# A change to a kernel

A Trainium2 kernel in Tile for eight cores. Each change is traced through the code before it is run; then its result is given, and at the end why.

## The inputs

From the reference program:

~~~python
kernel_name = 'mk_prb_d1_jaxref_r4_5be171'
~~~

The reference program's inputs, by name, type and shape, before any split over the cores:

~~~text
L0_attn_x: bfloat16 [8, 512, 256]
L0_attn_WQ: bfloat16 [256, 256]
L0_attn_WK: bfloat16 [256, 256]
L0_attn_WV: bfloat16 [256, 256]
L0_attn_WO: bfloat16 [256, 256]
L0_ffn_Wq: bfloat16 [16, 256, 64]
L0_ffn_Wk: bfloat16 [16, 256, 64]
L0_ffn_Wv: bfloat16 [16, 8, 256, 64]
L0_ffn_Wo: bfloat16 [16, 8, 64, 256]
L0_ffn_Wsel_v: bfloat16 [16, 8, 256]
L0_ffn_Wsel_o: bfloat16 [16, 8, 256]
L0_ffn_ln1_g: bfloat16 [256]
L0_ffn_ln1_b: bfloat16 [256]
L0_ffn_ln2_g: bfloat16 [256]
L0_ffn_ln2_b: bfloat16 [256]
L0_ffn_W1: bfloat16 [256, 1024]
L0_ffn_b1: bfloat16 [1024]
L0_ffn_W2: bfloat16 [1024, 256]
L0_ffn_b2: bfloat16 [256]
~~~

## The kernel

This version passes the check below.

~~~python
import numpy as np
import concourse.bass as bass
import concourse.tile as tile
from concourse import mybir
from concourse.masks import make_identity
FP32 = mybir.dt.float32
BF16 = mybir.dt.bfloat16
ACT = mybir.ActivationFunctionType
ALU = mybir.AluOpType
AX = mybir.AxisListType
SHIFT = 16.0
def input_shard_spec():
    return {"L0_attn_x": (("core_a", "core_b", "hbm"), None, None)}
def _rope_tables():
    half = 16
    inv = 10000.0 ** (-np.arange(half, dtype=np.float64) / half)
    ang = np.arange(512, dtype=np.float64)[None, :] * inv[:, None]
    cos = np.tile(np.cos(ang), (8, 1)).astype(np.float32)
    sin = np.tile(np.sin(ang), (8, 1)).astype(np.float32)
    return cos, sin
def kernel(tc, ins, outs):
    nc = tc.nc
    out = outs[0]
    x_d = ins["L0_attn_x"]
    cos_np, sin_np = _rope_tables()
    cos_d = nc.inline_tensor(cos_np, name="rope_cos")
    sin_d = nc.inline_tensor(sin_np, name="rope_sin")
    from contextlib import ExitStack
    with ExitStack() as es:
        def sb(name, bufs=1):
            return es.enter_context(tc.sbuf_pool(name=name, bufs=bufs))
        const = sb("const")
        wts = sb("wts")
        act = sb("act")
        wvp = sb("wvp", 6)
        wop = sb("wop", 3)
        gbp = sb("gbp", 4)
        work = sb("work", 2)
        ypool = sb("ypool", 2)
        vpool = sb("vpool", 5)
        ppool = sb("ppool", 2)
        small = sb("small", 4)
        dram = es.enter_context(tc.tile_pool(name="dram", bufs=1, space=bass.MemoryType.DRAM))
        early_es = ExitStack()
        early = early_es.enter_context(tc.sbuf_pool(name="early", bufs=1))
        early2 = early_es.enter_context(tc.sbuf_pool(name="early2", bufs=2))
        psA = es.enter_context(tc.psum_pool(name="psA", bufs=1))
        ps2 = es.enter_context(tc.psum_pool(name="ps2", bufs=2))
        def ld(out_, in_):
            return nc.sync.dma_start(out=out_, in_=in_)
        ident = const.tile([128, 128], BF16, name="ident")
        make_identity(nc, ident[:])
        ones = const.tile([128, 64], BF16, name="ones")
        nc.gpsimd.memset(ones[:], 1.0)
        tie = const.tile([128, 16, 8], FP32, name="tie")
        for e in range(8):
            nc.gpsimd.memset(tie[:, :, e], -1e-6 * e)
        epsb = const.tile([128, 1], FP32, name="epsb")
        nc.gpsimd.memset(epsb[:], 1e-5)
        shb = const.tile([128, 1], FP32, name="shb")
        nc.gpsimd.memset(shb[:], -SHIFT)
        nc.scalar.preload_act_table_set("natural_log_exp_and_others")
        xs = act.tile([128, 4, 256], BF16, name="xs")
        ld(xs[:], x_d[0].rearrange("(t p) d -> p t d", p=128))
        wsel = wts.tile([128, 2, 256], BF16, name="wsel")
        ld(wsel[:, 0, :], ins["L0_ffn_Wsel_v"].rearrange("h e d -> (h e) d"))
        ld(wsel[:, 1, :], ins["L0_ffn_Wsel_o"].rearrange("h e d -> (h e) d"))
        wk = early.tile([128, 16, 2, 64], BF16, name="wk")
        wq = early.tile([128, 16, 2, 64], BF16, name="wq")
        wqr = early.tile([128, 2, 4, 256], BF16, name="wqr")
        wkr = early.tile([128, 2, 4, 256], BF16, name="wkr")
        def load_qk_w(w_, n_):
            ld(w_[:].rearrange("a h j p -> a h (j p)"),
               ins[n_].rearrange("h (a j) p -> a h (j p)", j=2))
        def perm_qk_w(copy, wr, w_):
            for part in range(2):
                copy(wr[:, :, part, :].rearrange("a j (h i) -> a j h i", h=16),
                     w_[:, :, :, 16 * part:16 * part + 16].rearrange("a h j i -> a j h i"))
            copy(wr[:, :, 2:4, :].rearrange("a j c m -> a j (c m)").rearrange("a j (h i) -> a j h i", h=16),
                 w_[:, :, :, 32:64].rearrange("a h j i -> a j h i"))
        cos = const.tile([128, 512], BF16, name="cos")
        sin = const.tile([128, 512], BF16, name="sin")
        nc.gpsimd.dma_start(out=cos[:], in_=cos_d[:])
        nc.gpsimd.dma_start(out=sin[:], in_=sin_d[:])
        wv_t = {}
        def load_wv(h):
            t = wvp.tile([128, 8, 128], BF16, name="wv")
            ld(t[:], ins["L0_ffn_Wv"][h].rearrange("e (a j) p -> a e (j p)", j=2))
            wv_t[h] = t
        load_qk_w(wk, "L0_ffn_Wk")
        load_wv(0)
        load_wv(1)
        load_qk_w(wq, "L0_ffn_Wq")
        w1q = wts.tile([128, 2, 256], BF16, name="w1q")
        w1k = wts.tile([128, 2, 256], BF16, name="w1k")
        w1v = wts.tile([128, 2, 256], BF16, name="w1v")
        for w_, n_ in ((w1q, "L0_attn_WQ"), (w1k, "L0_attn_WK"), (w1v, "L0_attn_WV")):
            ld(w_[:], ins[n_].rearrange("(a j) c -> a j c", j=2))
        w1o = wts.tile([128, 4, 256], BF16, name="w1o")
        nc.gpsimd.memset(w1o[:], 0.0)
        wo_src = ins["L0_attn_WO"].rearrange("(g i r) c -> i r g c", g=4, i=4, r=16)
        for i in range(4):
            ld(w1o[32 * i:32 * i + 16, :, :], wo_src[i])
        w1qp = wts.tile([128, 2, 16, 32], BF16, name="w1qp")
        w1kp = wts.tile([128, 2, 16, 32], BF16, name="w1kp")
        for wp, w_ in ((w1qp, w1q), (w1kp, w1k)):
            nc.gpsimd.memset(wp[:], 0.0)
        load_wv(2)
        load_wv(3)
        V1 = act.tile([128, 4, 16, 32], BF16, name="V1")
        nc.gpsimd.memset(V1[:], 0.0)
        man = tc.manual_schedule(engines={mybir.EngineType.PE, mybir.EngineType.Activation, mybir.EngineType.DVE,
                                          mybir.EngineType.Pool})
        man.__enter__()
        def ln_stats(src_ap):
            st = small.tile([128, 6], FP32, name="bst")
            nc.vector.bn_stats(out=st[:], in_=src_ap)
            mv = small.tile([128, 2], FP32, name="bmv")
            nc.vector.bn_aggr(out=mv[:], in_=st[:])
            lg = small.tile([128, 1], FP32, name="blg")
            nc.scalar.activation(out=lg[:], in_=mv[:, 1:2], func=ACT.Ln, bias=epsb[:])
            rs = small.tile([128, 1], FP32, name="brs")
            nc.scalar.activation(out=rs[:], in_=lg[:], func=ACT.Exp, scale=-0.5)
            return mv, rs
        xn = act.tile([128, 4, 256], FP32, name="xn")
        xT = act.tile([128, 2, 512], BF16, name="xT")
        xTl = act.tile([128, 2, 512], BF16, name="xTl")
        wselT = wts.tile([128, 2, 256], BF16, name="wselT")
        pw = ps2.tile([128, 2, 256], BF16, name="Y")
        for g in range(2):
            for j in range(2):
                nc.tensor.transpose(pw[:, j, 128 * g:128 * g + 128], wsel[:, g, j::2], ident[:])
        nc.vector.tensor_copy(wselT[:], pw[:])
        for t in range(4):
            mv, rs = ln_stats(xs[:, t, :])
            nc.vector.tensor_scalar(out=xn[:, t, :], in0=xs[:, t, :], scalar1=mv[:, 0:1], scalar2=rs[:],
                                    op0=ALU.subtract, op1=ALU.mult)
            xhi = work.tile([128, 256], BF16, name="xhi")
            xlo = work.tile([128, 256], BF16, name="xlo")
            nc.vector.tensor_copy(xhi[:], xn[:, t, :])
            nc.vector.tensor_sub(xlo[:], xn[:, t, :], xhi[:])
            pt = ps2.tile([128, 2, 2, 128], BF16, name="S")
            for k, src in ((0, xhi), (1, xlo)):
                for j in range(2):
                    nc.tensor.transpose(pt[:, k, j, :], src[:, j::2], ident[:])
            nc.vector.tensor_copy(xT[:, :, 128 * t:128 * t + 128], pt[:, 0])
            nc.scalar.copy(xTl[:, :, 128 * t:128 * t + 128], pt[:, 1])
        gv = act.tile([128, 4, 128], FP32, name="gv")
        go = act.tile([128, 4, 128], BF16, name="go")
        logit = [act.tile([128, 4, 16, 8], FP32, name=f"logit{g}") for g in range(2)]
        def gate(g, dst):
            l4 = logit[g][:].rearrange("p t h e -> p (t h) e")
            lf = logit[g][:].rearrange("p t h e -> p (t h e)")
            m1 = early.tile([128, 64, 1], FP32, name="gm1")
            nc.vector.reduce_max(m1[:], l4, axis=AX.X)
            k1 = early.tile([128, 64, 8], FP32, name="gk1")
            nc.vector.tensor_tensor(k1[:], l4, m1[:].to_broadcast([128, 64, 8]), op=ALU.is_ge)
            nc.vector.scalar_tensor_tensor(k1[:], k1[:], -1e30, l4, op0=ALU.mult, op1=ALU.add)
            m2 = early.tile([128, 64, 1], FP32, name="gm2")
            nc.vector.reduce_max(m2[:], k1[:], axis=AX.X)
            k2 = early.tile([128, 64, 8], FP32, name="gk2")
            nc.vector.tensor_tensor(k2[:], l4, m2[:].to_broadcast([128, 64, 8]), op=ALU.is_ge)
            ex = early.tile([128, 512], FP32, name="gex")
            nc.scalar.activation(out=ex[:], in_=lf, func=ACT.Exp, scale=-1.0)
            nc.gpsimd.tensor_scalar(out=ex[:], in0=ex[:], scalar1=1e18, scalar2=None, op0=ALU.min)
            nc.scalar.activation(out=ex[:], in_=ex[:], func=ACT.Ln, bias=1.0)
            nc.scalar.activation(out=ex[:], in_=ex[:], func=ACT.Exp, scale=-1.0)
            nc.vector.tensor_mul(dst[:].rearrange("p t e -> p (t e)"), ex[:], k2[:].rearrange("p h e -> p (h e)"))
        for t in range(4):
            pl = ps2.tile([128, 2, 16, 8], FP32, name="S")
            ts = slice(128 * t, 128 * t + 128)
            n = 0
            for src in (xT, xTl):
                for j in range(2):
                    nc.tensor.matmul(pl[:].rearrange("p a h e -> p (a h e)"), src[:, j, ts], wselT[:, j, :],
                                     start=(n == 0), stop=(n == 3))
                    n += 1
            nc.vector.tensor_add(logit[0][:, t], pl[:, 0], tie[:])
            nc.vector.tensor_add(logit[1][:, t], pl[:, 1], tie[:])
        gate(0, gv)
        goT = act.tile([128, 512], BF16, name="goT")
        goT_d = dram.tile([128, 512], BF16, name="goT_d")
        def go_transpose():
            pg = ps2.tile([128, 512], BF16, name="S")
            for t in range(4):
                nc.tensor.transpose(pg[:, 128 * t:128 * t + 128], go[:, t, :], ident[:])
            nc.scalar.copy(goT[:], pg[:])
            ld(goT_d[:], goT[:])
        vts = {}
        ygs = {}
        def v_half(c, t, hh):
            if t == 0 and hh == 0:
                vts[c] = vpool.tile([128, 4, 2, 64], BF16, name="vt")
            vt = vts[c]
            ts = slice(128 * t, 128 * t + 128)
            if hh == 0:
                ygs[c] = ypool.tile([128, 2, 512], BF16, name="yg")
            yg = ygs[c]
            h = 2 * c + hh
            y = ps2.tile([128, 512], FP32, name="Y")
            for j in range(2):
                nc.tensor.matmul(y[:], xT[:, j, ts], wv_t[h][:, :, 64 * j:64 * j + 64],
                                 start=(j == 0), stop=(j == 1))
            nc.vector.tensor_tensor(
                yg[:, hh, :].rearrange("p (e q) -> p e q", e=8), y[:].rearrange("p (e q) -> p e q", e=8),
                gv[:, t, 8 * h:8 * h + 8].unsqueeze(2).to_broadcast([128, 8, 64]), op=ALU.mult)
            if hh == 1:
                a1 = ypool.tile([128, 2, 256], BF16, name="a1")
                nc.vector.tensor_add(a1[:], yg[:, :, 0:256], yg[:, :, 256:512])
                a2 = ypool.tile([128, 2, 128], BF16, name="a2")
                nc.vector.tensor_add(a2[:], a1[:, :, 0:128], a1[:, :, 128:256])
                nc.vector.tensor_add(vt[:, t], a2[:, :, 0:64], a2[:, :, 64:128])
        def v_unit(c, t):
            v_half(c, t, 0)
            v_half(c, t, 1)
        qk_d = [dram.tile([16, 64, 512], BF16, name=f"qk_d{i}") for i in range(2)]
        kq = act.tile([128, 16, 512], BF16, name="kq")
        kT = kq[:, 0:8, :]
        qT = kq[:, 8:16, :]
        flip = [0]
        def proj_bank():
            flip[0] = (flip[0] + 1) % 4
            if flip[0] < 2:
                return ps2.tile([128, 512], FP32, name="S")
            return psA.tile([128, 512], FP32, name="PV" if flip[0] == 2 else "SM")
        def proj(lhs, rhs, dst):
            pp = proj_bank()
            for j in range(2):
                nc.tensor.matmul(pp[:], lhs(j), rhs(j), start=(j == 0), stop=(j == 1))
            nc.scalar.copy(dst, pp[:])
        def rot(w_, a, part):
            e = early2.tile([128, 512], BF16, name=f"ro{part}")
            proj(lambda j: w_[:, j, part, 128 * a:128 * a + 128], lambda j: xT[:, j, :], e[:])
            return e
        def rope(qi, a, A, B):
            for eng, out_, ca, cb, op, r0 in ((nc.vector, "ra", cos, sin, "sub", 0), (nc.gpsimd, "rb", sin, cos, "add", 16)):
                r = early2.tile([128, 512], BF16, name=out_)
                t2 = early2.tile([128, 512], BF16, name="t" + out_)
                eng.tensor_mul(r[:], A[:], ca[:])
                eng.tensor_mul(t2[:], B[:], cb[:])
                (eng.tensor_sub if op == "sub" else eng.tensor_add)(r[:], r[:], t2[:])
                ld(qk_d[qi][8 * a:8 * a + 8, r0:r0 + 16, :], r[:])
        def pas(qi, w_, a2):
            e = early2.tile([128, 512], BF16, name="pas")
            proj(lambda j: w_[:, j, 2 + a2 // 2, 128 * (a2 % 2):128 * (a2 % 2) + 128], lambda j: xT[:, j, :], e[:])
            ld(qk_d[qi][4 * a2:4 * a2 + 4, 32:64, :], e[:])
        perm_qk_w(nc.scalar.copy, wkr, wk)
        perm_qk_w(nc.gpsimd.tensor_copy, wqr, wq)
        for wp, w_ in ((w1qp, w1q), (w1kp, w1k)):
            nc.gpsimd.tensor_copy(wp[:, :, :, 0:16], w_[:].rearrange("a j (h r) -> a j h r", h=16))
        vq = [(c, t) for c in range(3) for t in range(4)]
        def next_v():
            if vq:
                v_unit(*vq.pop(0))
        for a in range(2):
            for qi, w_, dstT in ((1, wkr, kT), (0, wqr, qT)):
                dv = qk_d[qi][:].rearrange("(c h) p s -> (h p) c s", h=2)
                A = rot(w_, a, 0)
                B = rot(w_, a, 1)
                next_v()
                pas(qi, w_, 2 * a)
                pas(qi, w_, 2 * a + 1)
                rope(qi, a, A, B)
                next_v()
                ld(dstT[:, 4 * a:4 * a + 4, :], dv[:, 4 * a:4 * a + 4, :])
        load_wv(4)
        load_wv(5)
        QT1 = act.tile([128, 4, 512], BF16, name="QT1")
        KT1 = act.tile([128, 4, 512], BF16, name="KT1")
        o1T = act.tile([128, 4, 512], BF16, name="o1T")
        gate(1, go)
        for g in range(4):
            for dst, wp in ((KT1, w1kp), (QT1, w1qp)):
                proj(lambda j: wp[:, j, 4 * g:4 * g + 4, :], lambda j: xT[:, j, :], dst[:, g, :])
            if g == 1:
                next_v()
        for t in range(4):
            pp = proj_bank()
            for j in range(2):
                nc.tensor.matmul(pp[:, 0:256], xT[:, j, 128 * t:128 * t + 128], w1v[:, j, :],
                                 start=(j == 0), stop=(j == 1))
            nc.scalar.copy(V1[:, t, :, 0:16], pp[:, 0:256].rearrange("p (h r) -> p h r", h=16))
        go_transpose()
        early_es.close()
        late = es.enter_context(tc.sbuf_pool(name="late", bufs=1, reuse_waits="tile"))
        ogpool = es.enter_context(tc.sbuf_pool(name="ogpool", bufs=4, reuse_waits="tile"))
        def softmax_norm(pv, sm, dst):
            L = work.tile([128, 512], FP32, name="L")
            nc.scalar.activation(out=L[:], in_=sm[:], func=ACT.Ln)
            nc.scalar.activation(out=L[:], in_=L[:], func=ACT.Exp, scale=-1.0)
            nc.vector.tensor_mul(dst, pv[:], L[:])
        Ps = {}
        def s_unit(c, t):
            if t == 0:
                Ps[c] = ppool.tile([128, 2, 4, 512], BF16, name="P", tag="P")
            P = Ps[c]
            ss = []
            for hh in range(2):
                s_ = ps2.tile([128, 512], FP32, name="S")
                nc.tensor.matmul(s_[:], kT[64 * hh:64 * hh + 64, c, 128 * t:128 * t + 128],
                                 qT[64 * hh:64 * hh + 64, c, :], start=True, stop=True)
                ss.append(s_)
            for hh in range(2):
                nc.scalar.activation(out=P[:, hh, t, :], in_=ss[hh][:], func=ACT.Exp, scale=0.125, bias=shb[:])
        oTs = {}
        def pv_unit(c):
            P, vt = Ps[c], vts[c]
            pv = psA.tile([128, 512], FP32, name="PV")
            sm = psA.tile([128, 512], FP32, name="SM")
            for t in range(4):
                for hh in range(2):
                    nc.tensor.matmul(sm[64 * hh:64 * hh + 64, :], ones[:], P[:, hh, t, :],
                                     start=(t == 0), stop=(t == 3))
            for t in range(4):
                for hh in range(2):
                    nc.tensor.matmul(pv[64 * hh:64 * hh + 64, :], vt[:, t, hh, :], P[:, hh, t, :],
                                     start=(t == 0), stop=(t == 3))
            oT = work.tile([128, 512], BF16, name="oT")
            softmax_norm(pv, sm, oT[:])
            oTs[c] = oT
        ogs = {}
        def og_unit(c, eh, es_):
            if (c, eh) not in ogs:
                ogs[c, eh] = ogpool.tile([128, 4, 512], BF16, name="og")
            og = ogs[c, eh]
            for e in es_:
                eng = nc.gpsimd if e >= (2 if c < 7 else 3) else nc.vector
                eng.tensor_mul(og[:, e, :], oTs[c][:], wos[c][1][eh][:, e, :])
        accs = []
        def o_unit(c, eh, ts_=range(4)):
            og, wo = ogs[c, eh], wos[c][0]
            if not accs:
                accs.extend(psA.tile([128, 2, 256], FP32, name=f"acc{i}") for i in range(2))
            for t in ts_:
                for e in range(4):
                    nc.tensor.matmul(accs[t // 2][:, t % 2, :], og[:, e, 128 * t:128 * t + 128],
                                     wo[:, 4 * eh + e, :],
                                     start=(c == 0 and eh == 0 and e == 0 and t % 2 == 0),
                                     stop=(c == 7 and eh == 1 and e == 3), skip_group_check=True)
        wos = {}
        def load_wo(c):
            wo = wop.tile([128, 8, 256], BF16, name="wo")
            for hh in range(2):
                ld(wo[64 * hh:64 * hh + 64], ins["L0_ffn_Wo"][2 * c + hh].rearrange("e p d -> p e d"))
            gbs = []
            for eh in range(2):
                gb = gbp.tile([128, 4, 512], BF16, name="gb")
                for hh in range(2):
                    h = 2 * c + hh
                    ld(gb[64 * hh:64 * hh + 64].rearrange("p e s -> p (e s)"),
                       goT_d[8 * h + 4 * eh:8 * h + 4 * eh + 4, :].rearrange("e s -> (e s)").unsqueeze(0)
                       .to_broadcast([64, 2048]))
                gbs.append(gb)
            wos[c] = (wo, gbs)
        P1s = {}
        def mha_s(g, t):
            n0 = 128 * t
            P1 = late.tile([128, 4, 512 - n0], BF16, name=f"P1{t}")
            P1s[g, t] = P1
            for i0 in (0, 2):
                ss = []
                for i in (i0, i0 + 1):
                    s_ = ps2.tile([128, 512], FP32, name="S")
                    nc.tensor.matmul(s_[:, n0:], KT1[32 * i:32 * i + 32, g, n0:n0 + 128],
                                     QT1[32 * i:32 * i + 32, g, n0:], start=True, stop=True)
                    ss.append(s_)
                for i in (i0, i0 + 1):
                    nc.scalar.activation(out=P1[:, i, :], in_=ss[i - i0][:, n0:], func=ACT.Exp, scale=0.25)
            nc.gpsimd.affine_select(out=P1[:, :, 0:128], in_=P1[:, :, 0:128],
                                    pattern=[[0, 4], [1, 128]], compare_op=ALU.is_ge, fill=0.0, base=0,
                                    channel_multiplier=-1)
        def mha_pv(g):
            pv = psA.tile([128, 512], FP32, name="PV")
            sm = psA.tile([128, 512], FP32, name="SM")
            for t in range(4):
                n0 = 128 * t
                for dst in (sm, pv):
                    for i in range(4):
                        lhs = ones[:, 0:32] if dst is sm else V1[:, t, 4 * g + i, :]
                        nc.tensor.matmul(dst[32 * i:32 * i + 32, n0:], lhs, P1s[g, t][:, i, :],
                                         start=(t == 0), stop=(t == 3), skip_group_check=True,
                                         tile_position=(0, 32 * i))
            softmax_norm(pv, sm, o1T[:, g, :])
        resb = act.tile([128, 4, 256], FP32, name="resb")
        lnb = {}
        for n_ in ("ln1_g", "ln1_b", "ln2_g", "ln2_b", "b2"):
            lnb[n_] = const.tile([128, 256], BF16, name=f"bc_{n_}")
        brow = const.tile([12, 128], BF16, name="brow")
        bcol = const.tile([128, 12], FP32, name="bcol")
        w1 = late.tile([128, 2, 1024], BF16, name="w1")
        w2 = late.tile([128, 8, 256], BF16, name="w2")
        def load_late():
            for n_, tb in lnb.items():
                ld(tb[:], ins["L0_ffn_" + n_][:].unsqueeze(0).to_broadcast([128, 256]))
            ld(w1[:], ins["L0_ffn_W1"].rearrange("(a j) f -> a j f", j=2))
            ld(w2[:], ins["L0_ffn_W2"].rearrange("(k a) d -> a k d", a=128))
            ld(brow[0:8, :], ins["L0_ffn_b1"].rearrange("(k a) -> k a", a=128))
            for n_, r0 in (("ln1_g", 8), ("ln1_b", 10)):
                src = ins["L0_ffn_" + n_].rearrange("(a j) -> j a", j=2)
                for j in range(2):
                    with nc.allow_non_contiguous_dma("tiny"):
                        ld(brow[r0 + j:r0 + j + 1, :], src[j:j + 1, :])
        def mha_out(t):
            pp = ps2.tile([128, 512], FP32, name="Y")
            for g in range(4):
                nc.tensor.matmul(pp[:, 0:256], o1T[:, g, 128 * t:128 * t + 128], w1o[:, g, :],
                                 start=(g == 0), stop=(g == 3))
            nc.vector.tensor_add(resb[:, t, :], pp[:, 0:256], xs[:, t, :])
            nc.gpsimd.tensor_add(resb[:, t, :], resb[:, t, :], lnb["ln2_b"][:])
        load_wo(0)
        for t in range(4):
            s_unit(0, t)
            next_v()
        load_wv(6)
        load_wv(7)
        load_late()
        mq = []
        for g in range(4):
            mq += [(mha_s, (g, t)) for t in range(4)] + [(mha_pv, (g,))]
        mq += [(mha_out, (t,)) for t in range(4)]
        def next_m():
            if mq:
                f, a_ = mq.pop(0)
                f(*a_)
        for c in range(8):
            if 0 < c and c + 3 < 8:
                load_wv(2 * c + 6)
                load_wv(2 * c + 7)
            if c < 7:
                load_wo(c + 1)
            pv_unit(c)
            for t in range(4):
                if c < 5:
                    v_half(c + 3, t, 0)
                if c > 0:
                    o_unit(c - 1, t // 2, [2 * (t % 2)])
                next_m()
                if c < 5:
                    v_half(c + 3, t, 1)
                if c > 0:
                    o_unit(c - 1, t // 2, [2 * (t % 2) + 1])
                if c < 7:
                    s_unit(c + 1, t)
                og_unit(c, t // 2, (2, 0) if t % 2 == 0 else (3, 1))
        pb = ps2.tile([128, 12], BF16, name="S")
        nc.tensor.transpose(pb[:], brow[:], ident[0:12, 0:12])
        nc.vector.tensor_copy(bcol[:], pb[:])
        srcb = act.tile([128, 4, 256], FP32, name="srcb")
        zT = act.tile([128, 2, 512], BF16, name="zT")
        hT = ppool.tile([128, 8, 512], BF16, name="hT", tag="P")
        yo = act.tile([128, 4, 256], BF16, name="yo")
        def ln1_unit(t):
            u = work.tile([128, 256], FP32, name="u")
            nc.vector.tensor_add(u[:], accs[t // 2][:, t % 2, :], xn[:, t, :])
            mv, rs = ln_stats(u[:])
            z = work.tile([128, 256], FP32, name="z")
            zb = work.tile([128, 256], BF16, name="zb")
            nc.vector.tensor_scalar(out=zb[:], in0=u[:], scalar1=mv[:, 0:1], scalar2=rs[:],
                                    op0=ALU.subtract, op1=ALU.mult)
            pt = ps2.tile([128, 2, 128], BF16, name="S")
            for j in range(2):
                nc.tensor.transpose(pt[:, j, :], zb[:, j::2], ident[:])
            for j in range(2):
                nc.scalar.activation(out=zT[:, j, 128 * t:128 * t + 128], in_=pt[:, j, :], func=ACT.Identity,
                                     scale=bcol[:, 8 + j:9 + j], bias=bcol[:, 10 + j:11 + j])
            nc.gpsimd.tensor_scalar(out=z[:], in0=u[:], scalar1=mv[:, 0:1], scalar2=rs[:],
                                    op0=ALU.subtract, op1=ALU.mult)
            nc.gpsimd.tensor_mul(z[:], z[:], lnb["ln1_g"][:])
            nc.gpsimd.tensor_add(z[:], z[:], lnb["ln1_b"][:])
            nc.gpsimd.tensor_add(srcb[:, t, :], z[:], lnb["b2"][:])
        def w1_unit(k, half):
            pp = ps2.tile([128, 512], FP32, name="Y")
            hs = slice(256 * half, 256 * half + 256)
            for j in range(2):
                nc.tensor.matmul(pp[:, 0:256], w1[:, j, 128 * k:128 * k + 128], zT[:, j, hs],
                                 start=(j == 0), stop=(j == 1))
            if k % 2 == 0:
                nc.scalar.activation(out=hT[:, k, hs], in_=pp[:, 0:256], func=ACT.Relu, bias=bcol[:, k:k + 1])
            else:
                nc.vector.tensor_scalar(out=hT[:, k, hs], in0=pp[:, 0:256], scalar1=bcol[:, k:k + 1], scalar2=0.0,
                                        op0=ALU.add, op1=ALU.max)
        def w2_unit(t):
            pp = ps2.tile([128, 512], FP32, name="S")
            for k in range(8):
                nc.tensor.matmul(pp[:, 0:256], hT[:, k, 128 * t:128 * t + 128], w2[:, k, :],
                                 start=(k == 0), stop=(k == 7))
            u = work.tile([128, 256], FP32, name="u")
            nc.vector.tensor_add(u[:], pp[:, 0:256], srcb[:, t, :])
            mv, rs = ln_stats(u[:])
            w = work.tile([128, 256], FP32, name="z")
            nc.vector.scalar_tensor_tensor(w[:], u[:], mv[:, 0:1], lnb["ln2_g"][:], op0=ALU.subtract, op1=ALU.mult)
            nc.vector.scalar_tensor_tensor(yo[:, t, :], w[:], rs[:], resb[:, t, :], op0=ALU.mult, op1=ALU.add)
        o_unit(7, 0)
        o_unit(7, 1, [0, 1])
        ln1_unit(0)
        ln1_unit(1)
        o_unit(7, 1, [2, 3])
        ln1_unit(2)
        ln1_unit(3)
        for half in range(2):
            for k in range(8):
                w1_unit(k, half)
            for t in (2 * half, 2 * half + 1):
                w2_unit(t)
        man.__exit__(None, None, None)
        every = kq[:].rearrange("p (r k) s -> p r (k s)", k=2)
        with tc.collective(replica_groups=[list(range(8))], shared_outs=[every], sems=1) as cc:
            (recv,) = cc.sems
            inc = cc.remote_dma_broadcast_einops(every, yo[:].rearrange("p t d -> p (t d)"), remote_sem=recv,
                                                 repeat="R p f -> S p R f")
            cc.wait_inc(recv, inc, acquire=[every])
        ev = every.rearrange("p r (t d) -> p r t d", t=4)
        for r in range(8):
            ld(out[r].rearrange("(t p) d -> p t d", p=128), ev[:, r])
~~~

## The check

Each version is built for the chip and then run in the instruction-level simulator with its race detector on. The run must end, and the outputs must be finite and agree with the reference within bounds. A version can fail by a data race, a semaphore race, a deadlock, NaN or inf, wrong values, a read of memory that it has not written, or a refusal by the build. The simulator fills memory that was never written with NaN and refuses most reads of bytes that still belong to an earlier tile. Tile gives a tile its slot at its first write; tiles of one tag take their slots in the order in which the code first writes them, while other ready work may be reordered; a deadlock over slots is found when the kernel is built.

## Change 1, to the kernel above

~~~diff
--- before.py
+++ after.py
@@ -112,15 +112,16 @@
         man = tc.manual_schedule(engines={mybir.EngineType.PE, mybir.EngineType.Activation, mybir.EngineType.DVE,
                                           mybir.EngineType.Pool})
         man.__enter__()
-        def ln_stats(src_ap):
-            st = small.tile([128, 6], FP32, name="bst")
-            nc.vector.bn_stats(out=st[:], in_=src_ap)
-            mv = small.tile([128, 2], FP32, name="bmv")
-            nc.vector.bn_aggr(out=mv[:], in_=st[:])
-            lg = small.tile([128, 1], FP32, name="blg")
-            nc.scalar.activation(out=lg[:], in_=mv[:, 1:2], func=ACT.Ln, bias=epsb[:])
-            rs = small.tile([128, 1], FP32, name="brs")
-            nc.scalar.activation(out=rs[:], in_=lg[:], func=ACT.Exp, scale=-0.5)
+        def ln_stats(src_aps):
+            n = len(src_aps)
+            mv = small.tile([128, n, 2], FP32, name="bmv")
+            for i, ap in enumerate(src_aps):
+                st = small.tile([128, 6], FP32, name="bst")
+                nc.vector.bn_stats(out=st[:], in_=ap)
+                nc.vector.bn_aggr(out=mv[:, i, :], in_=st[:])
+            rs = small.tile([128, n], FP32, name="brs")
+            nc.scalar.activation(out=rs[:], in_=mv[:, :, 1], func=ACT.Ln, bias=epsb[:])
+            nc.scalar.activation(out=rs[:], in_=rs[:], func=ACT.Exp, scale=-0.5)
             return mv, rs
         xn = act.tile([128, 4, 256], FP32, name="xn")
         xT = act.tile([128, 2, 512], BF16, name="xT")
@@ -130,29 +131,43 @@
         for g in range(2):
             for j in range(2):
                 nc.tensor.transpose(pw[:, j, 128 * g:128 * g + 128], wsel[:, g, j::2], ident[:])
-        nc.vector.tensor_copy(wselT[:], pw[:])
+        mv0, rs0 = ln_stats([xs[:, t, :] for t in range(4)])
+        xhis = []
+        xlos = []
         for t in range(4):
-            mv, rs = ln_stats(xs[:, t, :])
-            nc.vector.tensor_scalar(out=xn[:, t, :], in0=xs[:, t, :], scalar1=mv[:, 0:1], scalar2=rs[:],
+            nc.vector.tensor_scalar(out=xn[:, t, :], in0=xs[:, t, :], scalar1=mv0[:, t, 0:1], scalar2=rs0[:, t:t + 1],
                                     op0=ALU.subtract, op1=ALU.mult)
-            xhi = work.tile([128, 256], BF16, name="xhi")
-            xlo = work.tile([128, 256], BF16, name="xlo")
-            nc.vector.tensor_copy(xhi[:], xn[:, t, :])
-            nc.vector.tensor_sub(xlo[:], xn[:, t, :], xhi[:])
-            pt = ps2.tile([128, 2, 2, 128], BF16, name="S")
-            for k, src in ((0, xhi), (1, xlo)):
-                for j in range(2):
-                    nc.tensor.transpose(pt[:, k, j, :], src[:, j::2], ident[:])
-            nc.vector.tensor_copy(xT[:, :, 128 * t:128 * t + 128], pt[:, 0])
-            nc.scalar.copy(xTl[:, :, 128 * t:128 * t + 128], pt[:, 1])
+            xhi = early2.tile([128, 256], BF16, name="xhi")
+            nc.scalar.copy(xhi[:], xn[:, t, :])
+            xhis.append(xhi)
+            if t > 0:
+                xlo = early2.tile([128, 256], BF16, name="xlo")
+                nc.vector.tensor_sub(xlo[:], xn[:, t - 1, :], xhis[t - 1][:])
+                xlos.append(xlo)
+            if t == 3:
+                xlo = early2.tile([128, 256], BF16, name="xlo")
+                nc.vector.tensor_sub(xlo[:], xn[:, t, :], xhis[t][:])
+                xlos.append(xlo)
+            if t == 1:
+                nc.vector.tensor_copy(wselT[:], pw[:])
+            for tt in ([t - 1] if t > 0 else []) + ([3] if t == 3 else []):
+                pt = ps2.tile([128, 2, 2, 128], BF16, name="S")
+                for k, src in ((0, xhis[tt]), (1, xlos[tt])):
+                    for j in range(2):
+                        nc.tensor.transpose(pt[:, k, j, :], src[:, j::2], ident[:])
+                nc.vector.tensor_copy(xT[:, :, 128 * tt:128 * tt + 128], pt[:, 0])
+                nc.scalar.copy(xTl[:, :, 128 * tt:128 * tt + 128], pt[:, 1])
         gv = act.tile([128, 4, 128], FP32, name="gv")
         go = act.tile([128, 4, 128], BF16, name="go")
         logit = [act.tile([128, 4, 16, 8], FP32, name=f"logit{g}") for g in range(2)]
         def gate(g, dst):
             l4 = logit[g][:].rearrange("p t h e -> p (t h) e")
             lf = logit[g][:].rearrange("p t h e -> p (t h e)")
+            ex = early.tile([128, 512], FP32, name="gex")
+            nc.scalar.activation(out=ex[:], in_=lf, func=ACT.Exp, scale=-1.0)
             m1 = early.tile([128, 64, 1], FP32, name="gm1")
             nc.vector.reduce_max(m1[:], l4, axis=AX.X)
+            nc.vector.tensor_scalar(out=ex[:], in0=ex[:], scalar1=1e18, scalar2=None, op0=ALU.min)
             k1 = early.tile([128, 64, 8], FP32, name="gk1")
             nc.vector.tensor_tensor(k1[:], l4, m1[:].to_broadcast([128, 64, 8]), op=ALU.is_ge)
             nc.vector.scalar_tensor_tensor(k1[:], k1[:], -1e30, l4, op0=ALU.mult, op1=ALU.add)
@@ -160,9 +175,6 @@
             nc.vector.reduce_max(m2[:], k1[:], axis=AX.X)
             k2 = early.tile([128, 64, 8], FP32, name="gk2")
             nc.vector.tensor_tensor(k2[:], l4, m2[:].to_broadcast([128, 64, 8]), op=ALU.is_ge)
-            ex = early.tile([128, 512], FP32, name="gex")
-            nc.scalar.activation(out=ex[:], in_=lf, func=ACT.Exp, scale=-1.0)
-            nc.gpsimd.tensor_scalar(out=ex[:], in0=ex[:], scalar1=1e18, scalar2=None, op0=ALU.min)
             nc.scalar.activation(out=ex[:], in_=ex[:], func=ACT.Ln, bias=1.0)
             nc.scalar.activation(out=ex[:], in_=ex[:], func=ACT.Exp, scale=-1.0)
             nc.vector.tensor_mul(dst[:].rearrange("p t e -> p (t e)"), ex[:], k2[:].rearrange("p h e -> p (h e)"))
@@ -176,8 +188,8 @@
                                      start=(n == 0), stop=(n == 3))
                     n += 1
             nc.vector.tensor_add(logit[0][:, t], pl[:, 0], tie[:])
-            nc.vector.tensor_add(logit[1][:, t], pl[:, 1], tie[:])
-        gate(0, gv)
+            nc.scalar.copy(logit[1][:, t], pl[:, 1])
+            nc.gpsimd.tensor_add(logit[1][:, t], logit[1][:, t], tie[:])
         goT = act.tile([128, 512], BF16, name="goT")
         goT_d = dram.tile([128, 512], BF16, name="goT_d")
         def go_transpose():
@@ -248,6 +260,7 @@
         perm_qk_w(nc.gpsimd.tensor_copy, wqr, wq)
         for wp, w_ in ((w1qp, w1q), (w1kp, w1k)):
             nc.gpsimd.tensor_copy(wp[:, :, :, 0:16], w_[:].rearrange("a j (h r) -> a j h r", h=16))
+        gate(0, gv)
         vq = [(c, t) for c in range(3) for t in range(4)]
         def next_v():
             if vq:
@@ -257,11 +270,13 @@
                 dv = qk_d[qi][:].rearrange("(c h) p s -> (h p) c s", h=2)
                 A = rot(w_, a, 0)
                 B = rot(w_, a, 1)
-                next_v()
+                if (a, qi) != (0, 1):
+                    next_v()
                 pas(qi, w_, 2 * a)
                 pas(qi, w_, 2 * a + 1)
+                if (a, qi) != (0, 1):
+                    next_v()
                 rope(qi, a, A, B)
-                next_v()
                 ld(dstT[:, 4 * a:4 * a + 4, :], dv[:, 4 * a:4 * a + 4, :])
         load_wv(4)
         load_wv(5)
@@ -272,7 +287,7 @@
         for g in range(4):
             for dst, wp in ((KT1, w1kp), (QT1, w1qp)):
                 proj(lambda j: wp[:, j, 4 * g:4 * g + 4, :], lambda j: xT[:, j, :], dst[:, g, :])
-            if g == 1:
+            if g % 2 == 1:
                 next_v()
         for t in range(4):
             pp = proj_bank()
@@ -307,14 +322,15 @@
             P, vt = Ps[c], vts[c]
             pv = psA.tile([128, 512], FP32, name="PV")
             sm = psA.tile([128, 512], FP32, name="SM")
-            for t in range(4):
-                for hh in range(2):
-                    nc.tensor.matmul(sm[64 * hh:64 * hh + 64, :], ones[:], P[:, hh, t, :],
-                                     start=(t == 0), stop=(t == 3))
-            for t in range(4):
-                for hh in range(2):
-                    nc.tensor.matmul(pv[64 * hh:64 * hh + 64, :], vt[:, t, hh, :], P[:, hh, t, :],
-                                     start=(t == 0), stop=(t == 3))
+            for ts_ in ((0, 1, 2), (3,)):
+                for t in ts_:
+                    for hh in range(2):
+                        nc.tensor.matmul(sm[64 * hh:64 * hh + 64, :], ones[:], P[:, hh, t, :],
+                                         start=(t == 0), stop=(t == 3))
+                for t in ts_:
+                    for hh in range(2):
+                        nc.tensor.matmul(pv[64 * hh:64 * hh + 64, :], vt[:, t, hh, :], P[:, hh, t, :],
+                                         start=(t == 0), stop=(t == 3))
             oT = work.tile([128, 512], BF16, name="oT")
             softmax_norm(pv, sm, oT[:])
             oTs[c] = oT
@@ -353,22 +369,25 @@
                 gbs.append(gb)
             wos[c] = (wo, gbs)
         P1s = {}
-        def mha_s(g, t):
+        def mha_s(g, t, part=0):
             n0 = 128 * t
-            P1 = late.tile([128, 4, 512 - n0], BF16, name=f"P1{t}")
-            P1s[g, t] = P1
-            for i0 in (0, 2):
-                ss = []
-                for i in (i0, i0 + 1):
-                    s_ = ps2.tile([128, 512], FP32, name="S")
-                    nc.tensor.matmul(s_[:, n0:], KT1[32 * i:32 * i + 32, g, n0:n0 + 128],
-                                     QT1[32 * i:32 * i + 32, g, n0:], start=True, stop=True)
-                    ss.append(s_)
-                for i in (i0, i0 + 1):
-                    nc.scalar.activation(out=P1[:, i, :], in_=ss[i - i0][:, n0:], func=ACT.Exp, scale=0.25)
-            nc.gpsimd.affine_select(out=P1[:, :, 0:128], in_=P1[:, :, 0:128],
-                                    pattern=[[0, 4], [1, 128]], compare_op=ALU.is_ge, fill=0.0, base=0,
-                                    channel_multiplier=-1)
+            n = 512 - n0
+            if part == 0:
+                P1s[g, t] = late.tile([128, 4, n], BF16, name=f"P1{t}")
+            P1 = P1s[g, t]
+            heads = [2 * part, 2 * part + 1] if t < 2 else [0, 1, 2, 3]
+            ss = []
+            for i in heads:
+                s_ = ps2.tile([128, 512], FP32, name="S" if len(ss) < 2 else "Y")
+                nc.tensor.matmul(s_[:, 0:n], KT1[32 * i:32 * i + 32, g, n0:n0 + 128],
+                                 QT1[32 * i:32 * i + 32, g, n0:], start=True, stop=True)
+                ss.append(s_)
+            for i, s_ in zip(heads, ss):
+                nc.scalar.activation(out=P1[:, i, :], in_=s_[:, 0:n], func=ACT.Exp, scale=0.25)
+            if part == 1 or t >= 2:
+                nc.gpsimd.affine_select(out=P1[:, :, 0:128], in_=P1[:, :, 0:128],
+                                        pattern=[[0, 4], [1, 128]], compare_op=ALU.is_ge, fill=0.0, base=0,
+                                        channel_multiplier=-1)
         def mha_pv(g):
             pv = psA.tile([128, 512], FP32, name="PV")
             sm = psA.tile([128, 512], FP32, name="SM")
@@ -416,7 +435,7 @@
         load_late()
         mq = []
         for g in range(4):
-            mq += [(mha_s, (g, t)) for t in range(4)] + [(mha_pv, (g,))]
+            mq += [(mha_s, a_) for a_ in ((g, 0, 0), (g, 0, 1), (g, 1, 0), (g, 1, 1), (g, 2), (g, 3))] + [(mha_pv, (g,))]
         mq += [(mha_out, (t,)) for t in range(4)]
         def next_m():
             if mq:
@@ -445,31 +464,42 @@
         pb = ps2.tile([128, 12], BF16, name="S")
         nc.tensor.transpose(pb[:], brow[:], ident[0:12, 0:12])
         nc.vector.tensor_copy(bcol[:], pb[:])
+        b12 = const.tile([128, 256], FP32, name="b12")
+        nc.gpsimd.tensor_add(b12[:], lnb["ln1_b"][:], lnb["b2"][:])
         srcb = act.tile([128, 4, 256], FP32, name="srcb")
         zT = act.tile([128, 2, 512], BF16, name="zT")
         hT = ppool.tile([128, 8, 512], BF16, name="hT", tag="P")
         yo = act.tile([128, 4, 256], BF16, name="yo")
-        def ln1_unit(t):
-            u = work.tile([128, 256], FP32, name="u")
-            nc.vector.tensor_add(u[:], accs[t // 2][:, t % 2, :], xn[:, t, :])
-            mv, rs = ln_stats(u[:])
-            z = work.tile([128, 256], FP32, name="z")
-            zb = work.tile([128, 256], BF16, name="zb")
-            nc.vector.tensor_scalar(out=zb[:], in0=u[:], scalar1=mv[:, 0:1], scalar2=rs[:],
-                                    op0=ALU.subtract, op1=ALU.mult)
-            pt = ps2.tile([128, 2, 128], BF16, name="S")
-            for j in range(2):
-                nc.tensor.transpose(pt[:, j, :], zb[:, j::2], ident[:])
-            for j in range(2):
-                nc.scalar.activation(out=zT[:, j, 128 * t:128 * t + 128], in_=pt[:, j, :], func=ACT.Identity,
-                                     scale=bcol[:, 8 + j:9 + j], bias=bcol[:, 10 + j:11 + j])
-            nc.gpsimd.tensor_scalar(out=z[:], in0=u[:], scalar1=mv[:, 0:1], scalar2=rs[:],
-                                    op0=ALU.subtract, op1=ALU.mult)
-            nc.gpsimd.tensor_mul(z[:], z[:], lnb["ln1_g"][:])
-            nc.gpsimd.tensor_add(z[:], z[:], lnb["ln1_b"][:])
-            nc.gpsimd.tensor_add(srcb[:, t, :], z[:], lnb["b2"][:])
+        def ln1_pair(half):
+            tt = (2 * half, 2 * half + 1)
+            us = []
+            for t in tt:
+                u = work.tile([128, 256], FP32, name="u")
+                nc.vector.tensor_add(u[:], accs[half][:, t % 2, :], xn[:, t, :])
+                us.append(u)
+            mv, rs = ln_stats([u[:] for u in us])
+            zbs = []
+            for i, t in enumerate(tt):
+                zb = work.tile([128, 256], BF16, name="zb")
+                nc.vector.tensor_scalar(out=zb[:], in0=us[i][:], scalar1=mv[:, i, 0:1], scalar2=rs[:, i:i + 1],
+                                        op0=ALU.subtract, op1=ALU.mult)
+                zbs.append(zb)
+            for i, t in enumerate(tt):
+                pt = ps2.tile([128, 2, 128], BF16, name="S")
+                for j in range(2):
+                    nc.tensor.transpose(pt[:, j, :], zbs[i][:, j::2], ident[:])
+                for j in range(2):
+                    nc.scalar.activation(out=zT[:, j, 128 * t:128 * t + 128], in_=pt[:, j, :], func=ACT.Identity,
+                                         scale=bcol[:, 8 + j:9 + j], bias=bcol[:, 10 + j:11 + j])
+            for i, t in enumerate(tt):
+                z = work.tile([128, 256], FP32, name="z")
+                nc.gpsimd.tensor_scalar(out=z[:], in0=us[i][:], scalar1=mv[:, i, 0:1], scalar2=rs[:, i:i + 1],
+                                        op0=ALU.subtract, op1=ALU.mult)
+                nc.gpsimd.tensor_mul(z[:], z[:], lnb["ln1_g"][:])
+                nc.gpsimd.tensor_add(srcb[:, t, :], z[:], b12[:])
         def w1_unit(k, half):
-            pp = ps2.tile([128, 512], FP32, name="Y")
+            pp = (ps2.tile([128, 512], FP32, name="Y") if k % 4 < 2 else
+                  psA.tile([128, 512], FP32, name="PV" if k % 4 == 2 else "SM"))
             hs = slice(256 * half, 256 * half + 256)
             for j in range(2):
                 nc.tensor.matmul(pp[:, 0:256], w1[:, j, 128 * k:128 * k + 128], zT[:, j, hs],
@@ -479,29 +509,36 @@
             else:
                 nc.vector.tensor_scalar(out=hT[:, k, hs], in0=pp[:, 0:256], scalar1=bcol[:, k:k + 1], scalar2=0.0,
                                         op0=ALU.add, op1=ALU.max)
-        def w2_unit(t):
-            pp = ps2.tile([128, 512], FP32, name="S")
-            for k in range(8):
-                nc.tensor.matmul(pp[:, 0:256], hT[:, k, 128 * t:128 * t + 128], w2[:, k, :],
-                                 start=(k == 0), stop=(k == 7))
-            u = work.tile([128, 256], FP32, name="u")
-            nc.vector.tensor_add(u[:], pp[:, 0:256], srcb[:, t, :])
-            mv, rs = ln_stats(u[:])
-            w = work.tile([128, 256], FP32, name="z")
-            nc.vector.scalar_tensor_tensor(w[:], u[:], mv[:, 0:1], lnb["ln2_g"][:], op0=ALU.subtract, op1=ALU.mult)
-            nc.vector.scalar_tensor_tensor(yo[:, t, :], w[:], rs[:], resb[:, t, :], op0=ALU.mult, op1=ALU.add)
+        def w2_pair(half):
+            tt = (2 * half, 2 * half + 1)
+            us = []
+            for t in tt:
+                pp = ps2.tile([128, 512], FP32, name="S")
+                for k in range(8):
+                    nc.tensor.matmul(pp[:, 0:256], hT[:, k, 128 * t:128 * t + 128], w2[:, k, :],
+                                     start=(k == 0), stop=(k == 7))
+                u = work.tile([128, 256], FP32, name="u")
+                nc.vector.tensor_add(u[:], pp[:, 0:256], srcb[:, t, :])
+                us.append(u)
+            mv, rs = ln_stats([u[:] for u in us])
+            ws_ = []
+            for i, t in enumerate(tt):
+                w = work.tile([128, 256], FP32, name="z")
+                nc.vector.scalar_tensor_tensor(w[:], us[i][:], mv[:, i, 0:1], lnb["ln2_g"][:], op0=ALU.subtract, op1=ALU.mult)
+                ws_.append(w)
+            for i, t in enumerate(tt):
+                nc.vector.scalar_tensor_tensor(yo[:, t, :], ws_[i][:], rs[:, i:i + 1], resb[:, t, :], op0=ALU.mult, op1=ALU.add)
         o_unit(7, 0)
         o_unit(7, 1, [0, 1])
-        ln1_unit(0)
-        ln1_unit(1)
+        ln1_pair(0)
         o_unit(7, 1, [2, 3])
-        ln1_unit(2)
-        ln1_unit(3)
-        for half in range(2):
-            for k in range(8):
-                w1_unit(k, half)
-            for t in (2 * half, 2 * half + 1):
-                w2_unit(t)
+        for k in range(8):
+            w1_unit(k, 0)
+        ln1_pair(1)
+        w2_pair(0)
+        for k in range(8):
+            w1_unit(k, 1)
+        w2_pair(1)
         man.__exit__(None, None, None)
         every = kq[:].rearrange("p (r k) s -> p r (k s)", k=2)
         with tc.collective(replica_groups=[list(range(8))], shared_outs=[every], sems=1) as cc:
~~~

### Trace

1. The hunks, in order.
 - `ln_stats` takes a list: `bmv` becomes [128, n, 2], `brs` [128, n], and `blg` disappears.
 - The x prologue uses one statistics call for four t, `xhi`/`xlo` move to `early2`, the xlo and transpose work lags by one t, and the `wselT` copy moves to t == 1.
 - In `gate`, `gex` is written first and the min goes from Pool to DVE.
 - `logit[1]` becomes an ACT copy plus a Pool add.
 - `gate(0, gv)` moves below the weight permutes.
 - `next_v` is skipped twice in the first projection trip, moves above `rope`, and runs at g = 1 and 3.
 - `pv_unit` interleaves the SM and PV groups.
 - `mha_s` is split into parts, uses tag Y as well as S, and writes columns 0:n. `mq` grows.
 - The tail has `b12`, `ln1_pair`, four banks in `w1_unit`, `w2_pair`, and a new order.

2. `ln_stats`. For n = 4, `bn_aggr(out=mv[:, i, :])` fills i = 0..3, so `mv[:, :, 1]` is a [128, 4] read of written bytes with step 2. Ln writes `rs` and Exp rewrites it in place on ACT under Tile's dependencies. The scalar operands `mv0[:, t, 0:1]` and `rs0[:, t:t + 1]` are [128, 1] fp32. Tag `bmv` sees five tiles over four slots; the fifth takes `mv0`'s slot, whose last read is the fourth xn. Closed.

3. Do two `early2` slots suffice for the lag?
 - t=0: ACT writes xhi0.
 - t=1: ACT writes xhi1, DVE writes xlo0, the copy of `pw` runs, PE transposes tt=0.
 - t=2: xhi2 takes xhi0's slot; its readers, the sub and the tt=0 transposes, stand earlier in the code. Then xlo1 and tt=1.
 - t=3: xhi3 takes xhi1's slot (read out at t=2), xlo2 takes xlo0's, xlo3 takes xlo1's, then tt=2 and 3.
 Every release precedes the claim in program order. The ACT stream is xhi0, xhi1, xTl0, xhi2, xTl1, xhi3, xTl2, xTl3. The `pt` for tt=2 needs xT0 and xTl0, which are both issued at t=1. No cycle. `pw` holds one Y slot until t=1, and nothing else claims Y meanwhile. `wselT` is written before the logit matmuls.

4. Does rounding on ACT change x? `xlo` is taken from the same stored xhi, so hi + lo still reconstructs xn to the residual's precision. Not a value fault.

5. Logits and gate. `pl[:, 1]` is read by ACT while DVE reads `pl[:, 0]` in the same bank. The Trainium skill's PSUM page says two engines reading one bank and quadrant collide; Tile's bank dependency orders that pair. The Pool add touches only SBUF (`logit[1]`, `tie`), so the bar on Pool in PSUM does not apply to it. In `gate`, Exp writes `ex`, DVE applies the 1e18 cap, and only then Ln reads it, so a large Exp is capped as before. Gate 1 reuses the single `gex` slot after gate 0's `tensor_mul`, earlier in code.

6. Is `gv` written before its first reader? `gate(0, gv)` stands before the projection loop, and the first `next_v` is in its second trip. Yes.

7. Count of `next_v`: three trips of two give 6, g = 1 and 3 give 2, the four `s_unit(0, t)` give 4: 12, equal to `len(vq)`. Units (0,*), (1,0), (1,1) run in the loop on wv 0..3; wv 4 and 5 load before c = 2 units. `load_wv(6)` claims wv 0's slot after its last use. `vts[0..2]` are complete before `pv_unit(0)`. For `rope` after `next_v`, A and B sit in `ro0`/`ro1` with two slots, and the third trip's claim follows the first trip's rope. The reload of `dv` still follows pas and rope, covering heads 8a..8a+7.

8. `pv_unit`: t = 0, 1, 2 then 3, start only at t = 0, stop only at 3. SM and PV are separate banks; hh = 0 and 1 cover partitions 0–63 and 64–127, thus disjoint quadrants, so neither start clears the other's bits. Sums are unchanged.

9. `mha_s`, g=0. (0,0,0) creates P10 with n=512, heads 0, 1; (0,0,1) adds heads 2, 3 and then runs the mask over four written heads. t=1: n=384, the same. t=2: n=256, heads 0..3 into S, S, Y, Y; t=3: n=128. Each matmul and its Exp use `s_[:, 0:n]`, matching P1's width. Could row tiles share a bank? Heads lie in row groups 32i, but each has its own tile: the tiles of one call lie in different banks, and for t < 2 heads 2 and 3 take the S slots again only after the Exps of heads 0 and 1. Could Y block on `v_half`? The y of `v_half(c+3, t, 0)` has its DVE reader issued before `next_m`. Closed. `P10` of g=1 follows `mha_pv(0)` in the queue.

10. Does the queue drain? `mq` holds 4 × 7 + 4 = 32 entries; the loop pops 8 × 4 = 32. The last `mha_pv` is entry 27 (c=6, t=3), and `mha_out` 0..3 fall at c=7, t=0..3. `resb` is fully written, with no spare pop. PV and SM are claimed at c=1, 3, 5, 6 after that c's `pv_unit` norm was issued, so the single slots come free.

11. Tail. `b12` sums two loaded bf16 rows into fp32; `srcb` = z·g + b12 equals the former sum. `ln1_pair(0)` reads `accs[0]` after `o_unit(7, 1, [0, 1])`; `ln1_pair(1)` reads `accs[1]` after `[2, 3]`. A pair holds two `u`, two `zb`, two `z`, against two slots each; the next pair's claims follow all reads. `w2_pair(0)` takes `u` after `ln1_pair(1)`'s Pool reads, and its `z` slots after the Pool chain. `w1_unit(k, 0)` reads zT columns 0:256 from pair 0 only; half 1 follows pair 1. k=6 reuses PV after k=2's Relu, k=7 SM after k=3's max. hT is complete in columns 0:256 before `w2_pair(0)`.

12. Space. Early phase: persistent pools total 162944 bytes, `early` 23040, `early2` 16384, in all 202368 against about 212992. The late phase is smaller. PSUM: S and Y two each, PV, SM and two accs make 8 banks.

13. Weighing. No step left a fault. The riskiest new access is the four-head `mha_s` on S and Y amid `v_half`; it is closed by one tile per head and by the DVE reader of `y` issued earlier. The narrowest count is the 32-entry queue, which drains exactly. The forecast is a pass.

Verdict before the run: it passes the check (chance of passing: 90 in 100).

### Result

The version passed the check.

## Why change 1 passed

A near version read memory that it had not written, or went out of bounds:

~~~text
concourse.bass_interp.WorkerFailure: Worker process crashed during simulation: 1 (exit code 1), 2 (exit code 1), 3 (exit code 1), 4 (exit code 1), 5 (exit code 1), 6 (exit code 1), 7 (exit code 1), 8 (exit code 1)
Worker 1 raised RuntimeError: Attempt to read data for sbuf tensor vt_714 (id: 141) accessed memory that's uninitialized
(The other workers' errors are in this exception's `raised`, and on stderr.)
~~~

From that version to this one:

~~~diff
--- before.py
+++ after.py
@@ -288,5 +288,5 @@
             for dst, wp in ((KT1, w1kp), (QT1, w1qp)):
                 proj(lambda j: wp[:, j, 4 * g:4 * g + 4, :], lambda j: xT[:, j, :], dst[:, g, :])
-            if g == 1:
+            if g % 2 == 1:
                 next_v()
         for t in range(4):
~~~

The place most easily broken is the count of `next_v` calls. `vq` holds twelve units, `(c, t)` for three c and four t, and each one writes a quarter `vt[:, t]` of `vts[c]`.

Change 1 takes away two calls by `if (a, qi) != (0, 1):`, so the projection loop makes six. With `if g % 2 == 1:` the `for g in range(4)` loop makes two, and the `s_unit(0, t)` loop four: twelve in all, so `vts[2]` is whole before `pv_unit(2)` reads it.

The near version kept `if g == 1:`, one call, eleven in all. No later line calls `next_v`, and the calls `v_half(c + 3, t, 0)` of the main loop, whose c starts at 0, begin with `vts[3]`, so unit (2, 3) was never run. `vts[2]` had been created and its t = 0..2 written, and `pv_unit(2)` with `vt[:, t, hh, :]` at t = 3 then read bytes nobody wrote. The message names just such a tile: `vt_714` "accessed memory that's uninitialized". Which c the id stands for is not printed; by the count it is c = 2, since every other `vts[c]` gets all four of its quarters.

The deciding rule comes from the code's count and the message: every part of a tile that a matmul reads, as `pv_unit` reads `vt`, needs a writer before that matmul. In the kernel before the change the calls were eight, one and four, thirteen for twelve units, so `if vq:` absorbed the spare.

On a chip. No chip run of this version is shown, and a pass in the simulator leaves that open.

The trace in hindsight. The forecast was right. Step 7 decided it: 6 + 2 + 4 = 12, equal to `len(vq)`, with `vts[0..2]` complete before use. The result settles that count.

One step is false in part. Step 13 says "The narrowest count is the 32-entry queue, which drains exactly"; the `next_v` count is just as exact, twelve calls for twelve units, and it is the one that the near version missed by one.

The other recounts stand: `mq` 4 × 7 + 4 = 32 against 8 × 4 pops, and eight PSUM banks. Step 5's bank ordering rests on Tile's dependency tracking.

To carry over. When a change moves or guards calls that drain a work list through a helper that silently does nothing when empty, recount the calls on every loop trip against the list's length, since a shortfall shows only later, here as a tile part without a writer.
